# A change to a kernel

A Trainium2 kernel in Tile for eight cores. Each change is traced through the code before it is run; then its result is given, and at the end why.

## The inputs

From the reference program:

~~~python
kernel_name = 'mk_conv_attn_hybrid_d2_conv_nchw256_7828d5'
~~~

The reference program's inputs, by name, type and shape, before any split over the cores:

~~~text
x: bfloat16 [8, 256, 32, 32]
L0_conv_w_qkv: bfloat16 [256, 1536]
L0_conv_b_qkv: bfloat16 [1536]
L0_conv_w_out: bfloat16 [512, 256]
L0_conv_b_out: bfloat16 [256]
L1_attn_W: bfloat16 [256, 256]
L1_ffn_router_w: bfloat16 [8, 256]
L1_ffn_w1: bfloat16 [8, 256, 256]
L1_ffn_b1: bfloat16 [8, 256]
L1_ffn_w2: bfloat16 [8, 256, 256]
L1_ffn_b2: bfloat16 [8, 256]
~~~

## The kernel

This version passes the check below. Parts that the changes do not touch are left out, as marked.

~~~python
import concourse.bass as bass
import concourse.tile as tile
from concourse import mybir
from concourse.libnrt import PhysicalAddress, get_dma_mask_from_physical, logical_to_physical_core_id
F32 = mybir.dt.float32
BF16 = mybir.dt.bfloat16
ACTF = mybir.ActivationFunctionType
ALU = mybir.AluOpType
AX = mybir.AxisListType
GROUPS = [list(range(8))]
def input_shard_spec():
    return {"x": (("core_a", "core_b", "hbm"), None, None, None)}
def make_ident(nc, t):
    nc.gpsimd.memset(t, 0.0)
    nc.gpsimd.affine_select(
        out=t, in_=t, compare_op=ALU.not_equal, fill=1.0, base=0,
        pattern=[[-1, 128]], channel_multiplier=1,
    )
def kernel(tc, ins, outs):
    nc = tc.nc
    out = outs[0]
    x = ins["x"]
    w_qkv, b_qkv = ins["L0_conv_w_qkv"], ins["L0_conv_b_qkv"]
    w_out, b_out = ins["L0_conv_w_out"], ins["L0_conv_b_out"]
    W = ins["L1_attn_W"]
    rw, w1, b1, w2, b2 = (ins["L1_ffn_" + n] for n in ("router_w", "w1", "b1", "w2", "b2"))
    H = 8
    PE, ACT, DVE, POOL = (mybir.EngineType.PE, mybir.EngineType.Activation, mybir.EngineType.DVE, mybir.EngineType.Pool)
    with tc.tile_pool(name="const", bufs=1) as cp, \
         tc.tile_pool(name="ps", bufs=1, space=bass.MemoryType.PSUM) as pp:
        def big(n, dt=F32):
            return pp.tile([128, 4096 // (4 if dt == F32 else 2)], dt, name=n, tag="big", bufs=3)
        def mm(n, dt=F32):
            return pp.tile([128, 2048 // (4 if dt == F32 else 2)], dt, name=n, tag="mm", bufs=2)
        xT = cp.tile([128, 2, 1024], BF16, name="xT")
        wq = cp.tile([128, 2, 1536], BF16, name="wq")
        bq_st = cp.tile([128, 2, 64], BF16, name="bq_st")
        wz = cp.tile([128, 512], BF16, name="wz")
# ... lines 39 to 50 left out
        ident = cp.tile([128, 128], BF16, name="ident")
        make_ident(nc, ident[:])
        bv = cp.tile([128, 8, 64], BF16, name="bv")
        nc.gpsimd.dma_start(out=bv[:], in_=b_qkv.rearrange("(h t d) -> h t d", h=8, t=3)[:, 2, :].partition_broadcast(128))
        bo = cp.tile([128, 256], BF16, name="bo")
        nc.gpsimd.dma_start(out=bo[:], in_=b_out[:].partition_broadcast(128))
        wo = cp.tile([128, 8, 256], BF16, name="wo")
# ... lines 58 to 60 left out
        Wt = cp.tile([128, 2, 256], BF16, name="Wt")
        nc.sync.dma_start(out=Wt[:], in_=W.rearrange("(k p) d -> p k d", p=128))
        rb_st = cp.tile([128, 2, 256], BF16, name="rb_st")
# ... lines 64 to 66 left out
        b2t = cp.tile([128, 256], BF16, name="b2t")
        nc.gpsimd.memset(b2t[:], 0.0)
        nc.sync.dma_start(out=b2t[0:8, :], in_=b2[:])
        w1t = cp.tile([128, 8, 2, 256], BF16, name="w1t")
        w2t = cp.tile([128, 8, 2, 256], BF16, name="w2t")
# ... lines 72 to 74 left out
        neghalf = cp.tile([128, 8], F32, name="neghalf")
        nc.gpsimd.memset(neghalf[:], -0.5)
        rev = cp.tile([128, 4, 8], F32, name="rev")
        for e in range(8):
            nc.gpsimd.memset(rev[:, :, e:e + 1], float(8 - e))
        bqT = cp.tile([128, 24], F32, name="bqT")
        rbT = cp.tile([128, 2, 2, 8], BF16, name="rbT")
        b1T = cp.tile([128, 2, 8], F32, name="b1T")
        ones = cp.tile([128, 128], F32, name="ones")
        nc.gpsimd.memset(ones[:], 1.0)
        half = cp.tile([128, 1], F32, name="half")
        nc.gpsimd.memset(half[:], 0.5)
        ibo = cp.tile([128, 128], BF16, name="ibo")
        nc.gpsimd.memset(ibo[:], 1.0 / 128)
        cw = [cp.tile([128, 4, 128], BF16, name=f"cw{g}") for g in range(2)]
        for g in range(2):
            nc.gpsimd.memset(cw[g][:], 0.0)
        PIECES = [(0, 512, (0, 1)), (512, 256, (0, 1)), (768, 256, (0,)), (768, 256, (1,))]
        every = []
        for i, (_, ln, ds) in enumerate(PIECES):
            ev = cp.tile([128, 7, len(ds), ln], BF16, name=f"every{i}")
            nc.gpsimd.memset(ev[:], 0.0)
            every.append(ev)
        q_sb = cp.tile([128, 8, 512], BF16, name="q_sb")
        k_sb = cp.tile([128, 8, 1024], BF16, name="k_sb")
        v_sb = cp.tile([128, 8, 512], BF16, name="v_sb")
        resT = cp.tile([128, 8, 512], BF16, name="resT")
        Z = cp.tile([128, 9, 8], F32, name="Z")
        shift = cp.tile([128, 1], F32, name="shift")
        sched = tc.manual_schedule(engines={PE, ACT, DVE, POOL})
        sched.__enter__()
        def proj_q(h, on_act=False):
            ps = mm("psq")
            for kc in range(2):
# ... lines 109 to 115 left out
        def proj_k(h, hf):
            ps = mm("psk")
            for kc in range(2):
                for dup in range(2):
                    nc.tensor.matmul(ps[dup * 64:dup * 64 + 64, :], lhsT=wq5[:, kc, h, 1, :],
                                     rhs=xT[:, kc, hf * 512:hf * 512 + 512], start=kc == 0, stop=kc == 1)
            nc.vector.tensor_scalar(out=k_sb[:, h, hf * 512:hf * 512 + 512], in0=ps[:], scalar1=bqT[:, 3 * h + 1:3 * h + 2], scalar2=None, op0=ALU.add)
        def proj_v(jt):
            ps = mm("psv")
            for kc in range(2):
                nc.tensor.matmul(ps[:], lhsT=xT[:, kc, jt * 128:jt * 128 + 128], rhs=wq5[:, kc, :, 2, :], start=kc == 0, stop=kc == 1)
            nc.vector.tensor_tensor(out=v_sb[:, jt, :], in0=ps[:], in1=bv[:].rearrange("p h d -> p (h d)"), op=ALU.add)
        osum = {}
        def obank(c):
            t = osum[c // 2]
            o = (c % 2) * 256
            return (t[:, o:o + 256], t[:, 512 + o:512 + o + 256])
        def opre(p):
            t = osum[p] = big("osum")
            for hf in range(2):
                nc.tensor.matmul(t[:, hf * 512:hf * 512 + 512], lhsT=ibo[:], rhs=bo[:].unsqueeze(1).to_broadcast([128, 2, 256]), start=True, stop=False, skip_group_check=True)
            for c in (2 * p, 2 * p + 1):
                for hf in range(2):
                    nt = hf * 4 + c
                    for kc in range(2):
                        nc.tensor.matmul(obank(c)[hf][:, kc * 128:kc * 128 + 128], lhsT=xT[:, kc, nt * 128:nt * 128 + 128], rhs=ident[:], start=False, stop=False, skip_group_check=True)
        def oheads(p, hs):
            for c in (2 * p, 2 * p + 1):
                for h in hs:
                    for hf in range(2):
                        nc.tensor.matmul(obank(c)[hf], lhsT=resT[hf * 64:hf * 64 + 64, h, c * 128:c * 128 + 128], rhs=wo[hf * 64:hf * 64 + 64, h, :],
                                         start=False, stop=h == H - 1, skip_group_check=True)
        with tc.tile_pool(name="P", bufs=2) as Pp, tc.tile_pool(name="sm", bufs=2) as sp:
# ... lines 149 to 155 left out
            zjunk = sp.tile([128, 512], BF16, name="zjunk", bufs=1)
            by_dve = lambda h, jt: 1 <= h <= 6 and jt in (1, 2, 3, 4)
            def qk(s):
                h, jt = divmod(s, 8)
                if jt == 0:
                    Ps[h] = Pp.tile([128, 8, 1024], BF16, name="P")
                ps = sct[s] = big("pss")
                for hf in range(2):
                    nc.tensor.matmul(ps[:, hf * 512:hf * 512 + 512], lhsT=k_sb[hf * 64:hf * 64 + 64, h, jt * 128:jt * 128 + 128],
                                     rhs=q_sb[hf * 64:hf * 64 + 64, h, :], start=True, stop=True)
            def expo(s):
                h, jt = divmod(s, 8)
                acc = {} if by_dve(h, jt) else dict(accum_out=Z[:, h, jt:jt + 1])
                nc.scalar.activation(out=Ps[h][:, jt, :], in_=sct[s][:], func=ACTF.Exp, scale=0.125, **acc)
            def zsum(s):
                h, jt = divmod(s, 8)
                if by_dve(h, jt):
                    nc.vector.tensor_tensor_reduce(out=zjunk[:], in0=Ps[h][:, jt, 0:512], in1=Ps[h][:, jt, 512:1024], scale=1.0, scalar=0.0,
                                                   op0=ALU.add, op1=ALU.add, accum_out=Z[:, h, jt:jt + 1])
            def pv_scale(h):
                rz = sp.tile([128, 8], F32, name="rz")
                nc.vector.reciprocal(rz[:], Z[:, h, :])
                vs = sp.tile([128, 8, 64], BF16, name="vs")
                nc.vector.tensor_tensor(out=vs[:], in0=v_sb[:, :, h * 64:h * 64 + 64], in1=rz[:].unsqueeze(2).to_broadcast([128, 8, 64]), op=ALU.mult)
                pvs[h] = [vs, None]
            def pv_mm(h, jt, src=None):
                vs = pvs[h][0]
                if jt == 0:
                    pvs[h][1] = mm("pspv")
                acc = pvs[h][1]
                P = src if src is not None else Ps[h]
                for hf in range(2):
                    nc.tensor.matmul(acc[hf * 64:hf * 64 + 64, :], lhsT=vs[:, jt, :], rhs=P[:, jt, hf * 512:hf * 512 + 512],
                                     start=jt == 0, stop=jt == 7)
            def pv_out(h, parts=1):
                n = 512 // parts
                for i in range(parts):
                    nc.vector.tensor_copy(resT[:, h, i * n:i * n + n], pvs[h][1][:, i * n:i * n + n])
            def pv_one(h, jt):
                if jt == 0:
                    pvs[h] = [sp.tile([128, 8, 64], BF16, name="vs"), None]
                vs = pvs[h][0]
                rz = sp.tile([128, 1], F32, name="rz1")
                nc.vector.reciprocal(rz[:], Z[:, h, jt:jt + 1])
                nc.vector.tensor_scalar(out=vs[:, jt, :], in0=v_sb[:, jt, h * 64:h * 64 + 64], scalar1=rz[:], scalar2=None, op0=ALU.mult)
                pv_mm(h, jt)
            def l1_shift():
                sq = sp.tile([128, 512], F32, name="sq", bufs=1)
                wf = Wt[:].rearrange("p k d -> p (k d)")
                nc.gpsimd.tensor_tensor(out=sq[:], in0=wf, in1=wf, op=ALU.mult)
                ssq = sp.tile([128, 1], F32, name="ssq")
                nc.vector.tensor_reduce(out=ssq[:], in_=sq[:], axis=AX.X, op=ALU.add)
                ps = mm("pssq")
                nc.tensor.matmul(ps[:, 0:1], lhsT=ones[:], rhs=ssq[:], start=True, stop=True)
                tot = sp.tile([128, 1], F32, name="tot")
                nc.vector.tensor_copy(tot[:], ps[:, 0:1])
                root = sp.tile([128, 1], F32, name="root")
                nc.gpsimd.tensor_tensor(out=root[:], in0=tot[:], in1=half[:], op=ALU.pow)
                nc.gpsimd.tensor_scalar(out=shift[:], in0=root[:], scalar1=-3.2, scalar2=0.0, op0=ALU.mult, op1=ALU.add)
            def stage_small():
                tp = mm("tps", BF16)
                for i in range(2):
                    for k in range(2):
                        j = i * 2 + k
                        nc.tensor.transpose(tp[:, j * 128:j * 128 + 128], rb_st[:, i, k * 128:k * 128 + 128], ident[:])
                tpv = tp[:, 0:512].rearrange("p (i k e) -> p i k e", i=2, k=2)
                nc.vector.tensor_copy(rbT[:], tpv[:, :, :, 0:8])
                nc.vector.tensor_copy(b1T[:], tpv[:, 1, :, 0:8])
            proj_q(0, on_act=True)
            proj_k(0, 0)
            qk(0)
# ... lines 227 to 229 left out
            VJ = {1: [0], 2: [1], 3: [2, 3], 4: [4], 5: [5], 6: [6], 7: [7]}
            for s in range(64):
# ... lines 232 to 239 left out
                if h == 0:
                    for j in VJ.get(jt, []):
                        proj_v(j)
                if h > 0:
                    if jt == 1:
                        pv_scale(h - 1)
                    if jt == (3 if h < 7 else 2):
                        for j in range(4):
                            pv_mm(h - 1, j)
                    if jt == (5 if h < 7 else 3):
                        for j in range(4, 8):
                            pv_mm(h - 1, j)
                        pv_out(h - 1)
                if h == 3 and jt == 7:
                    l1_shift()
                if h == 4 and jt == 7:
                    stage_small()
                if s >= 2:
                    zsum(s - 2)
                if s + 3 < 64:
                    qk(s + 3)
                if h == 7:
                    if jt == 4:
                        for j in range(4):
                            pv_one(7, j)
                    if jt == 5:
                        pv_one(7, 4)
                    if jt == 6:
                        pv_one(7, 5)
                        opre(0)
                        oheads(0, range(7))
                    if jt == 7:
                        pv_one(7, 6)
                        opre(1)
                        pv_one(7, 7)
                        pv_out(7, parts=2)
                        oheads(0, [7])
                        oheads(1, range(8))
        lp = tc.alloc_tile_pool(name="late", bufs=1, reuse_waits="tile")
        t1 = lp.tile([128, 8, 256], F32, name="t1")
        t2 = t1
        xn = lp.tile([128, 8, 258], BF16, name="xn")
        nc.gpsimd.memset(xn[:, :, 256:258], 1.0)
        xnT = lp.tile([128, 2, 1024], BF16, name="xnT")
        zT = lp.tile([128, 2, 1024], BF16, name="zT")
        PT = lp.tile([128, 8, 1024], BF16, name="PT")
        xn2T = [lp.tile([128, 2, 512], BF16, name=f"xn2T{g}") for g in range(2)]
        u = lp.tile([128, 8, 256], BF16, name="u")
        st1 = lp.tile([128, 8, 2], F32, name="st1")
        rs1 = lp.tile([128, 8], F32, name="rs1")
        nm1 = lp.tile([128, 8], F32, name="nm1")
        st2 = lp.tile([128, 8, 2], F32, name="st2")
        rs2 = lp.tile([128, 8], F32, name="rs2")
        nm2 = lp.tile([128, 8], F32, name="nm2")
        RZ = lp.tile([128, 8], F32, name="RZ")
        ge = [lp.tile([128, 2, 512], BF16, name=f"ge{e}") for e in range(8)]
        cbc = [lp.tile([128, 8, 512], BF16, name=f"cbc{g}") for g in range(2)]
        cT = [lp.tile([128, 512], BF16, name=f"cT{g}") for g in range(2)]
        ob = [lp.tile([128, len(ds), ln], BF16, name=f"ob{i}") for i, (_, ln, ds) in enumerate(PIECES)]
        flag = lp.tile([1, 1], mybir.dt.int32, name="flag")
        with tc.tile_pool(name="wk", bufs=2) as wp, tc.tile_pool(name="sm1", bufs=4) as sp, \
             tc.tile_pool(name="dr", bufs=1, space=bass.MemoryType.DRAM) as dp:
            cd = [dp.tile([8, 512], BF16, name=f"cd{g}") for g in range(2)]
            def stats(src, st, nt):
                b6 = sp.tile([128, 6], F32, name="b6")
                nc.vector.bn_stats(b6[:], src)
                nc.vector.bn_aggr(st[:, nt, :], b6[:])
            def rstd(st, rs, nm, sl, eps):
                ve = sp.tile([128, 2], F32, name="ve")
                nc.gpsimd.tensor_scalar(out=ve[:], in0=st[:, sl, 1], scalar1=eps, scalar2=0.0, op0=ALU.add, op1=ALU.add)
                nc.gpsimd.tensor_tensor(out=rs[:, sl], in0=ve[:], in1=neghalf[:, 0:2], op=ALU.pow)
                ng = sp.tile([128, 2], F32, name="ng")
                nc.gpsimd.tensor_scalar(out=ng[:], in0=st[:, sl, 0], scalar1=-1.0, scalar2=0.0, op0=ALU.mult, op1=ALU.add)
                nc.gpsimd.tensor_tensor(out=nm[:, sl], in0=ng[:], in1=rs[:, sl], op=ALU.mult)
            def norm_a(dst, src, nm, rs, nt):
                nc.scalar.activation(out=dst, in_=src, func=ACTF.Identity, bias=nm[:, nt:nt + 1], scale=rs[:, nt:nt + 1])
            def norm_v(dst, src, st, rs, nt):
                nc.vector.tensor_scalar(out=dst, in0=src, scalar1=st[:, nt, 0:1], scalar2=rs[:, nt:nt + 1], op0=ALU.subtract, op1=ALU.mult)
            def pos(nt):
                return (nt % 4) * 2 + nt // 4
            def nat(j):
                return (j % 2) * 4 + j // 2
            def mid():
                for c in range(4):
                    for hf in range(2):
                        stats(obank(c)[hf], st1, hf * 4 + c)
                    rstd(st1, rs1, nm1, slice(c, 8, 4), 1e-5)
                tpa = big("tpa", BF16)
                def tview(c):
                    o = (c % 2) * 1024 + (c // 2) * 512
                    return tpa[:, o:o + 512]
                def xnorm(c, vec):
                    for hf in range(2):
                        nt = hf * 4 + c
                        if hf in vec:
                            norm_v(xn[:, nt, 0:256], obank(c)[hf], st1, rs1, nt)
                        else:
                            norm_a(xn[:, nt, 0:256], obank(c)[hf], nm1, rs1, nt)
                def trans(c):
                    for hf in range(2):
                        for k in range(2):
                            nc.tensor.transpose(tview(c)[:, (k * 2 + hf) * 128:(k * 2 + hf) * 128 + 128], xn[:, hf * 4 + c, k * 128:k * 128 + 128], ident[:])
                def tevac(c, eng):
                    o, i = xnT[:, :, c * 256:c * 256 + 256], tview(c).rearrange("p (k n) -> p k n", k=2)
                    if eng == "a":
                        nc.scalar.copy(out=o, in_=i)
                    else:
                        nc.vector.tensor_copy(o, i)
                def zproj(c):
                    zp = mm("zp")
                    for d in range(2):
                        for k in range(2):
                            nc.tensor.matmul(zp[:, d * 256:d * 256 + 256], lhsT=Wt[:, k, d * 128:d * 128 + 128], rhs=xnT[:, k, c * 256:c * 256 + 256], start=k == 0 and d == 0, stop=k == 1 and d == 1, skip_group_check=True)
                    nc.scalar.copy(out=zT[:, :, c * 256:c * 256 + 256], in_=zp[:].rearrange("p (d n) -> p d n", d=2))
                xnorm(0, ())
                trans(0)
                tevac(0, "a")
                xnorm(1, (1,))
                trans(1)
                zproj(0)
                tevac(1, "v")
                xnorm(2, (1,))
                trans(2)
                zproj(1)
                tevac(2, "v")
                xnorm(3, (1,))
                trans(3)
                zproj(2)
                tevac(3, "v")
                zproj(3)
                for p in range(2):
                    for hf in range(2):
                        n0 = hf * 4 + 2 * p
                        nc.vector.tensor_copy(t1[:, n0:n0 + 2, :], osum[p][:, hf * 512:hf * 512 + 512].rearrange("p (a n) -> p a n", a=2))
            ys = {}
            def y_mm(nt, js):
                for j in js:
                    nc.tensor.matmul(ys[nt], lhsT=PT[:, j, pos(nt) * 128:pos(nt) * 128 + 128], rhs=xn[:, nat(j), 0:257], start=j == 0, stop=j == 7)
            def y_alloc(which):
                if which == 0:
                    for nt in range(2):
                        ys[nt] = mm("psy")[:, 0:257]
                nts = {0: (2, 3), 1: (4, 5), 2: (6, 7)}[which]
                t = big("psyb")
                for i, nt in enumerate(nts):
                    ys[nt] = t[:, i * 512:i * 512 + 257]
            def l1_fast():
                for j in range(8):
                    S = big("S")
                    for hf in range(2):
                        for k in range(2):
                            nc.tensor.matmul(S[:, hf * 512:hf * 512 + 512], lhsT=zT[:, k, j * 128:j * 128 + 128], rhs=xnT[:, k, hf * 512:hf * 512 + 512], start=k == 0, stop=k == 1)
                    nc.scalar.activation(out=PT[:, j, :], in_=S[:], func=ACTF.Exp, bias=shift[:])
                    if j == 1:
                        y_alloc(0)
                    if j >= 1:
                        for nt in range(4):
                            y_mm(nt, [j - 1])
                y_alloc(1)
                y_mm(4, range(7))
                for nt in range(4):
                    y_mm(nt, [7])
                y_mm(4, [7])
            def l1_out(nt):
                y = ys[nt]
                nc.vector.reciprocal(RZ[:, nt:nt + 1], y[:, 256:257])
                nc.vector.scalar_tensor_tensor(out=t2[:, nt, :], in0=y[:, 0:256], scalar=RZ[:, nt:nt + 1], in1=t1[:, nt, :], op0=ALU.mult, op1=ALU.add)
                stats(t2[:, nt, :], st2, nt)
                if nt % 2 == 1:
                    rstd(st2, rs2, nm2, slice(nt - 1, nt + 1), 1e-5)
            xbs = {}
            def norm2(nt, act):
                xb = xbs[nt] = wp.tile([128, 256], BF16, name="xb", bufs=4)
                if act:
                    norm_a(xb[:], t2[:, nt, :], nm2, rs2, nt)
                else:
                    norm_v(xb[:], t2[:, nt, :], st2, rs2, nt)
                nc.gpsimd.tensor_tensor(out=u[:, nt, :], in0=t2[:, nt, :], in1=xb[:], op=ALU.add)
            def trans2(n0, act):
                g, i0 = n0 // 4, n0 % 4
                tp = mm("tpx2", BF16)
                for i in range(2):
                    for k in range(2):
                        nc.tensor.transpose(tp[:, (k * 2 + i) * 128:(k * 2 + i) * 128 + 128], xbs[n0 + i][:, k * 128:k * 128 + 128], ident[:])
                o, s = xn2T[g][:, :, i0 * 128:i0 * 128 + 256], tp[:, 0:512].rearrange("p (k n) -> p k n", k=2)
                if act:
                    nc.scalar.copy(out=o, in_=s)
                else:
                    nc.vector.tensor_copy(o, s)
            B3 = [128, 4, 8]
            def bc(t):
                return t.unsqueeze(2).to_broadcast(B3)
            rt = {}
            def router_a(g):
                ps = mm("psl")
                for i in range(4):
                    for k in range(2):
                        nc.tensor.matmul(ps[:, i * 8:i * 8 + 8], lhsT=xn2T[g][:, k, i * 128:i * 128 + 128], rhs=rbT[:, 0, k, :], start=(i == 0 and k == 0), stop=(i == 3 and k == 1), skip_group_check=True)
                psv = ps[:, 0:32].rearrange("p (t e) -> p t e", t=4)
                m4 = sp.tile([128, 4], F32, name="m4")
                d = sp.tile(B3, F32, name="d")
                nc.vector.tensor_reduce(out=m4[:], in_=psv, axis=AX.X, op=ALU.max)
                nc.vector.tensor_tensor(out=d[:], in0=psv, in1=bc(m4[:]), op=ALU.subtract)
                rt[g] = d
            def router_b(g):
                d = rt[g]
                th = sp.tile(B3, F32, name="th")
                nc.scalar.activation(out=th[:], in_=d[:], func=ACTF.Tanh, scale=0.5)
                key = sp.tile(B3, F32, name="key")
                nc.vector.scalar_tensor_tensor(out=key[:], in0=rev[:], scalar=2e-6, in1=d[:], op0=ALU.mult, op1=ALU.add)
                v8 = sp.tile(B3, F32, name="v8")
                for i in range(4):
                    nc.vector.max(out=v8[:, i, :], in_=key[:, i, :])
                den = sp.tile(B3, F32, name="den")
                nc.vector.tensor_scalar(out=den[:], in0=th[:], scalar1=-1.0, scalar2=1.0, op0=ALU.mult, op1=ALU.add)
                sel = sp.tile(B3, F32, name="sel")
                nc.vector.tensor_tensor(out=sel[:], in0=key[:], in1=v8[:, :, 1:2].to_broadcast(B3), op=ALU.is_ge)
                nc.vector.reciprocal(den[:], den[:])
                E = sp.tile(B3, F32, name="E")
                nc.vector.scalar_tensor_tensor(out=E[:], in0=th[:], scalar=1.0, in1=den[:], op0=ALU.add, op1=ALU.mult)
                s4 = sp.tile([128, 4], F32, name="s4")
                nc.vector.tensor_tensor(out=sel[:], in0=sel[:], in1=E[:], op=ALU.mult)
                nc.vector.tensor_reduce(out=s4[:], in_=E[:], axis=AX.X, op=ALU.add)
                dn = sp.tile([128, 4], F32, name="dn")
                nc.vector.tensor_reduce(out=dn[:], in_=sel[:], axis=AX.X, op=ALU.add)
                nc.vector.scalar_tensor_tensor(out=dn[:], in0=s4[:], scalar=1e-12, in1=dn[:], op0=ALU.mult, op1=ALU.max)
                nc.vector.reciprocal(dn[:], dn[:])
                nc.vector.tensor_tensor(out=cw[g][:, :, 0:8], in0=sel[:], in1=bc(dn[:]), op=ALU.mult)
            def router_c(g):
                tp = mm("tpc", BF16)
                for i in range(4):
                    nc.tensor.transpose(tp[:, i * 128:i * 128 + 128], cw[g][:, i, :], ident[:])
                nc.vector.tensor_copy(cT[g][:], tp[:, 0:512])
                nc.sync.dma_start(out=cd[g][:], in_=cT[g][0:8, :])
                nc.sync.dma_start(out=cbc[g][:, 0:4], in_=cd[g][0:4, :].partition_broadcast(128))
                nc.sync.dma_start(out=cbc[g][:, 4:8], in_=cd[g][4:8, :].partition_broadcast(128))
            def up(g, e):
                hp = big("hp")
                for f in range(2):
                    for k in range(2):
                        nc.tensor.matmul(hp[:, f * 512:f * 512 + 512], lhsT=w1t[:, e, k, f * 128:f * 128 + 128], rhs=xn2T[g][:, k, :], start=k == 0, stop=k == 1)
                for f in range(2):
                    nc.scalar.activation(out=ge[e][:, f, :], in_=hp[:, f * 512:f * 512 + 512], func=ACTF.Gelu, bias=b1T[:, f, e:e + 1])
            def scale(g, e):
                nc.vector.tensor_tensor(out=ge[e][:], in0=ge[e][:], in1=cbc[g][:, e, :].unsqueeze(1).to_broadcast([128, 2, 512]), op=ALU.mult)
            def down(q, e, dst, first):
                for d, ps in dst:
                    for f in range(2):
                        nc.tensor.matmul(ps, lhsT=w2t[:, e, f, d * 128:d * 128 + 128], rhs=ge[e][:, f, q * 256:q * 256 + 256],
                                         start=(e == 0 and f == 0 and d == first), stop=False, skip_group_check=True)
            def finish(g, q, dst):
                for d, ps in dst:
                    for i in range(2):
                        nt = g * 4 + q * 2 + i
                        nc.tensor.matmul(ps[:, i * 128:i * 128 + 128], lhsT=u[:, nt, d * 128:d * 128 + 128], rhs=ident[:], start=False, stop=False, skip_group_check=True)
                    nc.tensor.matmul(ps, lhsT=b2t[:, d * 128:d * 128 + 128], rhs=cT[g][:, q * 256:q * 256 + 256], start=False, stop=True, skip_group_check=True)
            def tail():
                l1_out(0)
                l1_out(1)
                l1_out(2)
                l1_out(3)
                norm2(0, True)
                norm2(1, True)
                y_mm(5, range(8))
                y_alloc(2)
                y_mm(6, range(8))
                trans2(0, True)
                norm2(2, True)
                norm2(3, True)
                l1_out(4)
                l1_out(5)
                y_mm(7, range(8))
                trans2(2, True)
                l1_out(6)
                l1_out(7)
                router_a(0)
                up(0, 0)
                router_b(0)
                norm2(4, False)
                norm2(5, False)
                up(0, 1)
                trans2(4, False)
                norm2(6, False)
                norm2(7, False)
                up(0, 2)
                router_c(0)
                trans2(6, False)
                up(0, 3)
                router_a(1)
                up(0, 4)
                router_b(1)
                up(0, 5)
                up(0, 6)
                router_c(1)
                up(0, 7)
            def check():
                f4 = sp.tile([128, 8], F32, name="f4", bufs=1)
                zf = Z[:, 0:8].rearrange("p a b -> p (a b)")
                nc.vector.tensor_reduce(out=f4[:, 0:1], in_=zf, axis=AX.X, op=ALU.max)
                nc.vector.tensor_reduce(out=f4[:, 1:2], in_=zf, axis=AX.X, op=ALU.min)
                nc.vector.tensor_reduce(out=f4[:, 2:3], in_=RZ[:], axis=AX.X, op=ALU.max)
                nc.vector.tensor_reduce(out=f4[:, 3:4], in_=RZ[:], axis=AX.X, op=ALU.min)
                nc.vector.tensor_scalar(out=f4[:, 4:5], in0=f4[:, 0:1], scalar1=1e33, scalar2=None, op0=ALU.is_gt)
                nc.vector.scalar_tensor_tensor(out=f4[:, 5:6], in0=f4[:, 1:2], scalar=1e-26, in1=f4[:, 4:5], op0=ALU.is_lt, op1=ALU.max)
                nc.vector.scalar_tensor_tensor(out=f4[:, 6:7], in0=f4[:, 2:3], scalar=1e26, in1=f4[:, 5:6], op0=ALU.is_gt, op1=ALU.max)
                nc.vector.scalar_tensor_tensor(out=f4[:, 7:8], in0=f4[:, 3:4], scalar=1e-33, in1=f4[:, 6:7], op0=ALU.is_lt, op1=ALU.max)
                ps = mm("psf")
                nc.tensor.matmul(ps[0:1, 0:1], lhsT=f4[:, 7:8], rhs=ones[:, 0:1], start=True, stop=True)
                nc.vector.tensor_copy(flag[:], ps[0:1, 0:1])
            def l0_safe():
                for h in range(H):
                    nmx = sp.tile([128, 8], F32, name="nmx")
                    for jt in range(8):
                        S = big("S0")
                        for hf in range(2):
                            nc.tensor.matmul(S[:, hf * 512:hf * 512 + 512], lhsT=k_sb[hf * 64:hf * 64 + 64, h, jt * 128:jt * 128 + 128],
                                             rhs=q_sb[hf * 64:hf * 64 + 64, h, :], start=True, stop=True)
                        nc.vector.tensor_reduce(out=nmx[:, jt:jt + 1], in_=S[:], axis=AX.X, op=ALU.max)
                        nc.vector.tensor_scalar(out=nmx[:, jt:jt + 1], in0=nmx[:, jt:jt + 1], scalar1=-0.125, scalar2=None, op0=ALU.mult)
                        nc.scalar.activation(out=PT[:, jt, :], in_=S[:], func=ACTF.Exp, scale=0.125, bias=nmx[:, jt:jt + 1], accum_out=Z[:, h, jt:jt + 1])
                    rz = sp.tile([128, 8], F32, name="rzs")
                    nc.vector.reciprocal(rz[:], Z[:, h, :])
                    vs = wp.tile([128, 8, 64], BF16, name="vss", bufs=1)
                    nc.vector.tensor_tensor(out=vs[:], in0=v_sb[:, :, h * 64:h * 64 + 64], in1=rz[:].unsqueeze(2).to_broadcast([128, 8, 64]), op=ALU.mult)
                    pvs[h] = [vs, None]
                    for jt in range(8):
                        pv_mm(h, jt, PT)
                    pv_out(h)
            def l1_safe():
                for j in range(8):
                    S = big("S1")
                    for hf in range(2):
                        for k in range(2):
                            nc.tensor.matmul(S[:, hf * 512:hf * 512 + 512], lhsT=xnT[:, k, j * 128:j * 128 + 128], rhs=zT[:, k, hf * 512:hf * 512 + 512], start=k == 0, stop=k == 1)
                    nmx = sp.tile([128, 1], F32, name="nmx1")
                    nc.vector.tensor_reduce(out=nmx[:], in_=S[:], axis=AX.X, op=ALU.max)
                    nc.vector.tensor_scalar(out=nmx[:], in0=nmx[:], scalar1=-1.0, scalar2=None, op0=ALU.mult)
                    Pn = wp.tile([128, 1024], BF16, name="Pn", bufs=1)
                    nc.scalar.activation(out=Pn[:], in_=S[:], func=ACTF.Exp, bias=nmx[:])
                    tp = mm("tpp", BF16)
                    for m in range(8):
                        nc.tensor.transpose(tp[:, m * 128:m * 128 + 128], Pn[:, m * 128:m * 128 + 128], ident[:])
                    nc.vector.tensor_copy(PT[:, :, j * 128:j * 128 + 128], tp[:].rearrange("p (m n) -> p m n", m=8))
                y_alloc(0)
                y_alloc(1)
                for nt in range(5):
                    y_mm(nt, range(8))
            mid()
            l1_fast()
            tail()
            check()
            sched.__exit__(None, None, None)
            rv = nc.values_load(flag[0:1, 0:1], min_val=0, max_val=128)
            with tc.If(rv != 0, preferred_fallthrough_block=False):
                l0_safe()
                for p in range(2):
                    opre(p)
                    oheads(p, range(8))
                mid()
                l1_safe()
                tail()
            ov = out.rearrange("b (d p) h w -> p b d (h w)", p=128)
            with tc.collective(replica_groups=GROUPS, shared_outs=[ev[:] for ev in every], sems=len(PIECES)) as tcc:
                def send(i):
                    n0, ln, ds = PIECES[i]
                    for arm in tc.SwitchCoreId([mybir.EngineType.Pool]):
                        rank = arm.logical % 8
                        base = arm.logical - rank
                        me = arm.pa.phys
                        if rank == 0:
                            total = 0
                            for r in range(1, 8):
                                src = logical_to_physical_core_id(base + r, arm.node_id_4, trn_type="TRN2")
                                total += bin(get_dma_mask_from_physical(src, me)).count("1")
                            tcc.wait_entry_barrier(synchronizes=[every[i][:]])
                            tcc.wait_inc(tcc.sems[i], total, acquire=[every[i][:]])
                        else:
                            dst = logical_to_physical_core_id(base, arm.node_id_4, trn_type="TRN2")
                            pa = PhysicalAddress.from_phys(dst, node_id=arm.node_id_4)
                            tcc.remote_dma(
                                every[i][:, rank - 1], ob[i][:],
                                remote_sem=tcc.sems[i], pid=pa.pnc, routing_id=pa.rid,
                                dma_engine_mask=get_dma_mask_from_physical(me, dst),
                            )
                    for j, d in enumerate(ds):
                        eng = nc.sync if d == 0 else nc.scalar
                        eng.dma_start(out=ov[:, 0, d, n0:n0 + ln], in_=ob[i][:, j, :])
                        eng.dma_start(out=ov[:, 1:8, d, n0:n0 + ln], in_=every[i][:, :, j, :])
# ... lines 628 to 662 left out
~~~

## The check

Each version is built for the chip and then run in the instruction-level simulator with its race detector on. The run must end, and the outputs must be finite and agree with the reference within bounds. A version can fail by a data race, a semaphore race, a deadlock, NaN or inf, wrong values, a read of memory that it has not written, or a refusal by the build. The simulator fills memory that was never written with NaN and refuses most reads of bytes that still belong to an earlier tile. Tile gives a tile its slot at its first write; tiles of one tag take their slots in the order in which the code first writes them, while other ready work may be reordered; a deadlock over slots is found when the kernel is built.

## Change 1, to the kernel above

~~~diff
--- before.py
+++ after.py
@@ -191,27 +191,33 @@
                 n = 512 // parts
                 for i in range(parts):
                     nc.vector.tensor_copy(resT[:, h, i * n:i * n + n], pvs[h][1][:, i * n:i * n + n])
-            def pv_one(h, jt):
-                if jt == 0:
+            def pv_few(h, j0, j1):
+                if j0 == 0:
                     pvs[h] = [sp.tile([128, 8, 64], BF16, name="vs"), None]
-                vs = pvs[h][0]
-                rz = sp.tile([128, 1], F32, name="rz1")
-                nc.vector.reciprocal(rz[:], Z[:, h, jt:jt + 1])
-                nc.vector.tensor_scalar(out=vs[:, jt, :], in0=v_sb[:, jt, h * 64:h * 64 + 64], scalar1=rz[:], scalar2=None, op0=ALU.mult)
-                pv_mm(h, jt)
-            def l1_shift():
-                sq = sp.tile([128, 512], F32, name="sq", bufs=1)
-                wf = Wt[:].rearrange("p k d -> p (k d)")
-                nc.gpsimd.tensor_tensor(out=sq[:], in0=wf, in1=wf, op=ALU.mult)
-                ssq = sp.tile([128, 1], F32, name="ssq")
-                nc.vector.tensor_reduce(out=ssq[:], in_=sq[:], axis=AX.X, op=ALU.add)
-                ps = mm("pssq")
-                nc.tensor.matmul(ps[:, 0:1], lhsT=ones[:], rhs=ssq[:], start=True, stop=True)
-                tot = sp.tile([128, 1], F32, name="tot")
-                nc.vector.tensor_copy(tot[:], ps[:, 0:1])
-                root = sp.tile([128, 1], F32, name="root")
-                nc.gpsimd.tensor_tensor(out=root[:], in0=tot[:], in1=half[:], op=ALU.pow)
-                nc.gpsimd.tensor_scalar(out=shift[:], in0=root[:], scalar1=-3.2, scalar2=0.0, op0=ALU.mult, op1=ALU.add)
+                vs, n = pvs[h][0], j1 - j0
+                rz = sp.tile([128, 8], F32, name="rz")
+                nc.vector.reciprocal(rz[:, 0:n], Z[:, h, j0:j1])
+                nc.vector.tensor_tensor(out=vs[:, j0:j1], in0=v_sb[:, j0:j1, h * 64:h * 64 + 64], in1=rz[:, 0:n].unsqueeze(2).to_broadcast([128, n, 64]), op=ALU.mult)
+                for j in range(j0, j1):
+                    pv_mm(h, j)
+            shf = {}
+            def l1_shift(step):
+                if step == 0:
+                    sq = sp.tile([128, 512], F32, name="sq", bufs=1)
+                    wf = Wt[:].rearrange("p k d -> p (k d)")
+                    nc.gpsimd.tensor_tensor(out=sq[:], in0=wf, in1=wf, op=ALU.mult)
+                    shf["sq"] = sq
+                if step == 1:
+                    ssq = shf["ssq"] = sp.tile([128, 1], F32, name="ssq")
+                    nc.vector.tensor_reduce(out=ssq[:], in_=shf["sq"][:], axis=AX.X, op=ALU.add)
+                if step == 2:
+                    ps = mm("pssq")
+                    nc.tensor.matmul(ps[:, 0:1], lhsT=ones[:], rhs=shf["ssq"][:], start=True, stop=True)
+                    tot = sp.tile([128, 1], F32, name="tot")
+                    nc.vector.tensor_copy(tot[:], ps[:, 0:1])
+                    root = sp.tile([128, 1], F32, name="root")
+                    nc.gpsimd.tensor_tensor(out=root[:], in0=tot[:], in1=half[:], op=ALU.pow)
+                    nc.gpsimd.tensor_scalar(out=shift[:], in0=root[:], scalar1=-3.2, scalar2=0.0, op0=ALU.mult, op1=ALU.add)
             def stage_small():
                 tp = mm("tps", BF16)
                 for i in range(2):
@@ -240,41 +246,59 @@
                 if h == 0:
                     for j in VJ.get(jt, []):
                         proj_v(j)
-                if h > 0:
+                if 0 < h < 7:
                     if jt == 1:
                         pv_scale(h - 1)
-                    if jt == (3 if h < 7 else 2):
+                    if jt == 3:
                         for j in range(4):
                             pv_mm(h - 1, j)
-                    if jt == (5 if h < 7 else 3):
+                    if jt == 5:
                         for j in range(4, 8):
                             pv_mm(h - 1, j)
                         pv_out(h - 1)
-                if h == 3 and jt == 7:
-                    l1_shift()
-                if h == 4 and jt == 7:
+                if s == 30:
+                    l1_shift(0)
+                if s == 33:
+                    l1_shift(1)
+                if s == 38:
+                    l1_shift(2)
+                if s == 46:
                     stage_small()
                 if s >= 2:
                     zsum(s - 2)
-                if s + 3 < 64:
+                if h < 7 and s + 3 < 59:
                     qk(s + 3)
                 if h == 7:
+                    if jt == 0:
+                        opre(0)
+                    elif jt < 6:
+                        qk(s + 2)
+                    if jt == 1:
+                        pv_scale(6)
+                        oheads(0, [0, 1, 2])
+                    if jt == 2:
+                        for j in range(4):
+                            pv_mm(6, j)
+                    if jt == 3:
+                        for j in range(4, 8):
+                            pv_mm(6, j)
+                        pv_out(6)
                     if jt == 4:
-                        for j in range(4):
-                            pv_one(7, j)
+                        oheads(0, [3, 4, 5])
                     if jt == 5:
-                        pv_one(7, 4)
+                        pv_few(7, 0, 4)
                     if jt == 6:
-                        pv_one(7, 5)
-                        opre(0)
-                        oheads(0, range(7))
+                        oheads(0, [6])
+                        pv_few(7, 4, 5)
                     if jt == 7:
-                        pv_one(7, 6)
+                        pv_few(7, 5, 6)
                         opre(1)
-                        pv_one(7, 7)
+                        pv_few(7, 6, 7)
+                        oheads(1, [0])
+                        pv_few(7, 7, 8)
                         pv_out(7, parts=2)
                         oheads(0, [7])
-                        oheads(1, range(8))
+                        oheads(1, range(1, 8))
         lp = tc.alloc_tile_pool(name="late", bufs=1, reuse_waits="tile")
         t1 = lp.tile([128, 8, 256], F32, name="t1")
         t2 = t1
@@ -300,16 +324,12 @@
         with tc.tile_pool(name="wk", bufs=2) as wp, tc.tile_pool(name="sm1", bufs=4) as sp, \
              tc.tile_pool(name="dr", bufs=1, space=bass.MemoryType.DRAM) as dp:
             cd = [dp.tile([8, 512], BF16, name=f"cd{g}") for g in range(2)]
-            def stats(src, st, nt):
-                b6 = sp.tile([128, 6], F32, name="b6")
-                nc.vector.bn_stats(b6[:], src)
-                nc.vector.bn_aggr(st[:, nt, :], b6[:])
             def rstd(st, rs, nm, sl, eps):
                 ve = sp.tile([128, 2], F32, name="ve")
                 nc.gpsimd.tensor_scalar(out=ve[:], in0=st[:, sl, 1], scalar1=eps, scalar2=0.0, op0=ALU.add, op1=ALU.add)
-                nc.gpsimd.tensor_tensor(out=rs[:, sl], in0=ve[:], in1=neghalf[:, 0:2], op=ALU.pow)
                 ng = sp.tile([128, 2], F32, name="ng")
                 nc.gpsimd.tensor_scalar(out=ng[:], in0=st[:, sl, 0], scalar1=-1.0, scalar2=0.0, op0=ALU.mult, op1=ALU.add)
+                nc.gpsimd.tensor_tensor(out=rs[:, sl], in0=ve[:], in1=neghalf[:, 0:2], op=ALU.pow)
                 nc.gpsimd.tensor_tensor(out=nm[:, sl], in0=ng[:], in1=rs[:, sl], op=ALU.mult)
             def norm_a(dst, src, nm, rs, nt):
                 nc.scalar.activation(out=dst, in_=src, func=ACTF.Identity, bias=nm[:, nt:nt + 1], scale=rs[:, nt:nt + 1])
@@ -319,58 +339,50 @@
                 return (nt % 4) * 2 + nt // 4
             def nat(j):
                 return (j % 2) * 4 + j // 2
+            def stats2(srcs, st, nts):
+                b6 = [sp.tile([128, 6], F32, name="b6") for _ in srcs]
+                for t, src in zip(b6, srcs):
+                    nc.vector.bn_stats(t[:], src)
+                for t, nt in zip(b6, nts):
+                    nc.vector.bn_aggr(st[:, nt, :], t[:])
             def mid():
+                zps = [mm("zp"), mm("zp")]
+                for i in range(5):
+                    nc.tensor.matmul(zps[0][:], lhsT=wz[:, 0:128], rhs=wz[:], start=True, stop=True)
                 for c in range(4):
-                    for hf in range(2):
-                        stats(obank(c)[hf], st1, hf * 4 + c)
+                    stats2(obank(c), st1, (c, c + 4))
                     rstd(st1, rs1, nm1, slice(c, 8, 4), 1e-5)
                 tpa = big("tpa", BF16)
                 def tview(c):
                     o = (c % 2) * 1024 + (c // 2) * 512
                     return tpa[:, o:o + 512]
-                def xnorm(c, vec):
+                def xnorm(c):
                     for hf in range(2):
                         nt = hf * 4 + c
-                        if hf in vec:
-                            norm_v(xn[:, nt, 0:256], obank(c)[hf], st1, rs1, nt)
-                        else:
-                            norm_a(xn[:, nt, 0:256], obank(c)[hf], nm1, rs1, nt)
+                        norm_a(xn[:, nt, 0:256], obank(c)[hf], nm1, rs1, nt)
                 def trans(c):
                     for hf in range(2):
                         for k in range(2):
                             nc.tensor.transpose(tview(c)[:, (k * 2 + hf) * 128:(k * 2 + hf) * 128 + 128], xn[:, hf * 4 + c, k * 128:k * 128 + 128], ident[:])
-                def tevac(c, eng):
-                    o, i = xnT[:, :, c * 256:c * 256 + 256], tview(c).rearrange("p (k n) -> p k n", k=2)
-                    if eng == "a":
-                        nc.scalar.copy(out=o, in_=i)
-                    else:
-                        nc.vector.tensor_copy(o, i)
+                    nc.vector.tensor_copy(xnT[:, :, c * 256:c * 256 + 256], tview(c).rearrange("p (k n) -> p k n", k=2))
                 def zproj(c):
-                    zp = mm("zp")
+                    zp = zps[c]
                     for d in range(2):
                         for k in range(2):
                             nc.tensor.matmul(zp[:, d * 256:d * 256 + 256], lhsT=Wt[:, k, d * 128:d * 128 + 128], rhs=xnT[:, k, c * 256:c * 256 + 256], start=k == 0 and d == 0, stop=k == 1 and d == 1, skip_group_check=True)
-                    nc.scalar.copy(out=zT[:, :, c * 256:c * 256 + 256], in_=zp[:].rearrange("p (d n) -> p d n", d=2))
-                xnorm(0, ())
-                trans(0)
-                tevac(0, "a")
-                xnorm(1, (1,))
-                trans(1)
-                zproj(0)
-                tevac(1, "v")
-                xnorm(2, (1,))
-                trans(2)
-                zproj(1)
-                tevac(2, "v")
-                xnorm(3, (1,))
-                trans(3)
-                zproj(2)
-                tevac(3, "v")
+                    nc.vector.tensor_copy(zT[:, :, c * 256:c * 256 + 256], zp[:].rearrange("p (d n) -> p d n", d=2))
+                    if c < 2:
+                        zps.append(mm("zp"))
+                for c in range(4):
+                    xnorm(c)
+                    trans(c)
+                    if c:
+                        zproj(c - 1)
                 zproj(3)
                 for p in range(2):
                     for hf in range(2):
                         n0 = hf * 4 + 2 * p
-                        nc.vector.tensor_copy(t1[:, n0:n0 + 2, :], osum[p][:, hf * 512:hf * 512 + 512].rearrange("p (a n) -> p a n", a=2))
+                        nc.scalar.copy(out=t1[:, n0:n0 + 2, :], in_=osum[p][:, hf * 512:hf * 512 + 512].rearrange("p (a n) -> p a n", a=2))
             ys = {}
             def y_mm(nt, js):
                 for j in js:
@@ -400,21 +412,23 @@
                 for nt in range(4):
                     y_mm(nt, [7])
                 y_mm(4, [7])
-            def l1_out(nt):
-                y = ys[nt]
-                nc.vector.reciprocal(RZ[:, nt:nt + 1], y[:, 256:257])
-                nc.vector.scalar_tensor_tensor(out=t2[:, nt, :], in0=y[:, 0:256], scalar=RZ[:, nt:nt + 1], in1=t1[:, nt, :], op0=ALU.mult, op1=ALU.add)
-                stats(t2[:, nt, :], st2, nt)
-                if nt % 2 == 1:
-                    rstd(st2, rs2, nm2, slice(nt - 1, nt + 1), 1e-5)
-            xbs = {}
+            def l1_out(n0):
+                nts = (n0, n0 + 1)
+                for nt in nts:
+                    nc.vector.reciprocal(RZ[:, nt:nt + 1], ys[nt][:, 256:257])
+                for nt in nts:
+                    nc.vector.scalar_tensor_tensor(out=t2[:, nt, :], in0=ys[nt][:, 0:256], scalar=RZ[:, nt:nt + 1], in1=t1[:, nt, :], op0=ALU.mult, op1=ALU.add)
+                stats2([t2[:, nt, :] for nt in nts], st2, nts)
+                rstd(st2, rs2, nm2, slice(n0, n0 + 2), 1e-5)
+            def resid(nt):
+                nc.gpsimd.tensor_tensor(out=u[:, nt, :], in0=t2[:, nt, :], in1=xbs[nt][:], op=ALU.add)
+            xbs = [lp.tile([128, 256], BF16, name=f"xb{nt}") for nt in range(8)]
             def norm2(nt, act):
-                xb = xbs[nt] = wp.tile([128, 256], BF16, name="xb", bufs=4)
+                xb = xbs[nt]
                 if act:
                     norm_a(xb[:], t2[:, nt, :], nm2, rs2, nt)
                 else:
                     norm_v(xb[:], t2[:, nt, :], st2, rs2, nt)
-                nc.gpsimd.tensor_tensor(out=u[:, nt, :], in0=t2[:, nt, :], in1=xb[:], op=ALU.add)
             def trans2(n0, act):
                 g, i0 = n0 // 4, n0 % 4
                 tp = mm("tpx2", BF16)
@@ -473,8 +487,8 @@
                 nc.sync.dma_start(out=cd[g][:], in_=cT[g][0:8, :])
                 nc.sync.dma_start(out=cbc[g][:, 0:4], in_=cd[g][0:4, :].partition_broadcast(128))
                 nc.sync.dma_start(out=cbc[g][:, 4:8], in_=cd[g][4:8, :].partition_broadcast(128))
-            def up(g, e):
-                hp = big("hp")
+            def up(g, e, hp_tile=None):
+                hp = hp_tile if hp_tile is not None else big("hp")
                 for f in range(2):
                     for k in range(2):
                         nc.tensor.matmul(hp[:, f * 512:f * 512 + 512], lhsT=w1t[:, e, k, f * 128:f * 128 + 128], rhs=xn2T[g][:, k, :], start=k == 0, stop=k == 1)
@@ -493,56 +507,48 @@
                         nt = g * 4 + q * 2 + i
                         nc.tensor.matmul(ps[:, i * 128:i * 128 + 128], lhsT=u[:, nt, d * 128:d * 128 + 128], rhs=ident[:], start=False, stop=False, skip_group_check=True)
                     nc.tensor.matmul(ps, lhsT=b2t[:, d * 128:d * 128 + 128], rhs=cT[g][:, q * 256:q * 256 + 256], start=False, stop=True, skip_group_check=True)
-            def tail():
+            def tail(cb=None, cc=None):
                 l1_out(0)
-                l1_out(1)
                 l1_out(2)
-                l1_out(3)
                 norm2(0, True)
                 norm2(1, True)
                 y_mm(5, range(8))
                 y_alloc(2)
                 y_mm(6, range(8))
+                y_mm(7, range(8))
                 trans2(0, True)
                 norm2(2, True)
                 norm2(3, True)
                 l1_out(4)
-                l1_out(5)
-                y_mm(7, range(8))
+                hp = big("hp")
+                for i in range(4):
+                    nc.tensor.matmul(hp[:, 0:512], lhsT=wz[:, 0:128], rhs=wz[:], start=True, stop=True)
                 trans2(2, True)
+                router_a(0)
+                up(0, 0, hp)
                 l1_out(6)
-                l1_out(7)
-                router_a(0)
-                up(0, 0)
+                if cb:
+                    cb()
                 router_b(0)
+                up(0, 1)
+                if cc:
+                    cc()
                 norm2(4, False)
                 norm2(5, False)
-                up(0, 1)
                 trans2(4, False)
-                norm2(6, False)
-                norm2(7, False)
                 up(0, 2)
-                router_c(0)
-                trans2(6, False)
-                up(0, 3)
-                router_a(1)
-                up(0, 4)
-                router_b(1)
-                up(0, 5)
-                up(0, 6)
-                router_c(1)
-                up(0, 7)
-            def check():
-                f4 = sp.tile([128, 8], F32, name="f4", bufs=1)
+            def check_a():
                 zf = Z[:, 0:8].rearrange("p a b -> p (a b)")
                 nc.vector.tensor_reduce(out=f4[:, 0:1], in_=zf, axis=AX.X, op=ALU.max)
                 nc.vector.tensor_reduce(out=f4[:, 1:2], in_=zf, axis=AX.X, op=ALU.min)
+                nc.vector.tensor_scalar(out=f4[:, 4:5], in0=f4[:, 0:1], scalar1=1e33, scalar2=None, op0=ALU.is_gt)
+                nc.vector.scalar_tensor_tensor(out=f4[:, 5:6], in0=f4[:, 1:2], scalar=1e-26, in1=f4[:, 4:5], op0=ALU.is_lt, op1=ALU.max)
+            def check_b():
                 nc.vector.tensor_reduce(out=f4[:, 2:3], in_=RZ[:], axis=AX.X, op=ALU.max)
                 nc.vector.tensor_reduce(out=f4[:, 3:4], in_=RZ[:], axis=AX.X, op=ALU.min)
-                nc.vector.tensor_scalar(out=f4[:, 4:5], in0=f4[:, 0:1], scalar1=1e33, scalar2=None, op0=ALU.is_gt)
-                nc.vector.scalar_tensor_tensor(out=f4[:, 5:6], in0=f4[:, 1:2], scalar=1e-26, in1=f4[:, 4:5], op0=ALU.is_lt, op1=ALU.max)
                 nc.vector.scalar_tensor_tensor(out=f4[:, 6:7], in0=f4[:, 2:3], scalar=1e26, in1=f4[:, 5:6], op0=ALU.is_gt, op1=ALU.max)
                 nc.vector.scalar_tensor_tensor(out=f4[:, 7:8], in0=f4[:, 3:4], scalar=1e-33, in1=f4[:, 6:7], op0=ALU.is_lt, op1=ALU.max)
+            def check_c():
                 ps = mm("psf")
                 nc.tensor.matmul(ps[0:1, 0:1], lhsT=f4[:, 7:8], rhs=ones[:, 0:1], start=True, stop=True)
                 nc.vector.tensor_copy(flag[:], ps[0:1, 0:1])
@@ -584,11 +590,11 @@
                 y_alloc(1)
                 for nt in range(5):
                     y_mm(nt, range(8))
+            f4 = lp.tile([128, 8], F32, name="f4")
             mid()
+            check_a()
             l1_fast()
-            tail()
-            check()
-            sched.__exit__(None, None, None)
+            tail(check_b, check_c)
             rv = nc.values_load(flag[0:1, 0:1], min_val=0, max_val=128)
             with tc.If(rv != 0, preferred_fallthrough_block=False):
                 l0_safe()
@@ -598,6 +604,23 @@
                 mid()
                 l1_safe()
                 tail()
+            for nt in range(4):
+                resid(nt)
+            router_c(0)
+            norm2(6, False)
+            norm2(7, False)
+            up(0, 3)
+            trans2(6, False)
+            up(0, 4)
+            router_a(1)
+            up(0, 5)
+            router_b(1)
+            for nt in range(4, 8):
+                resid(nt)
+            up(0, 6)
+            up(0, 7)
+            router_c(1)
+            sched.__exit__(None, None, None)
             ov = out.rearrange("b (d p) h w -> p b d (h w)", p=128)
             with tc.collective(replica_groups=GROUPS, shared_outs=[ev[:] for ev in every], sems=len(PIECES)) as tcc:
                 def send(i):
~~~

### Trace

1. Hunks in order.
 - `pv_one` becomes `pv_few(h, j0, j1)`: tags `vs` and `rz`, `Z[:, 7, j0:j1]`. `l1_shift` becomes three steps handing `sq` and `ssq` through `shf`.
 - Main loop: head 7 gets its own order. `opre(0)` moves to s=56, `qk` runs at s+2, `stage_small` moves to s=46. Tags `big` (3 slots of 2 banks) and `mm` (2 slots of 1 bank).
 - `stats` becomes `stats2`; `rstd` is reordered.
 - `mid`: a `zps` list, five filler matmuls from `wz`, all norms on ACT, evacuations on DVE, `t1` copies on ACT.
 - `l1_out` takes pairs; `resid` is split from `norm2`; `xbs` become eight tiles in `late`.
 - `up` takes an optional tile. `tail` is shortened, with callbacks.
 - `check` is split in three; `f4` moves to `late`.
 - The rest of the tail goes after `tc.If`, and `sched.__exit__` after that.

2. `big` slots in head 7. At s=55 the last general call is `qk(58)`, since `s + 3 < 59`. Head 7 then calls `qk(s + 2)` for jt 1 to 5, giving 59 to 63, so no score tile is skipped or repeated. Call the slots A, B, C holding 56, 57, 58. `opre(0)` at s=56 needs A, freed by `expo(56)`. 59 takes B after `expo(57)`, 60 takes C after `expo(58)`, 61 takes B, 62 C, 63 B. `opre(1)` at s=63 takes C after `expo(62)`; `tpa` takes B after `expo(63)`. Could `expo(s)` stand later than these calls? Its call is among the omitted loop lines. The old `qk(s + 3)` already needed tile s's slot with three buffers, in manual order, and that version passes, so the place of `expo(s)` serves that line. The same placement serves the new calls.

3. `mm` slots in the loop. `pspv(6)` is first written at s=58 and freed by `pv_out(6)` at s=59. `pspv(7)` starts at s=61. `pssq` at s=38 is jt 6 of head 4, after `pv_out(3)` at jt 5, and `tot` empties it. `tps` at s=46 is jt 6 of head 5, likewise after `pv_out(4)`. No printed holder spans two further requests.

4. `pv_few` data. (7,0,4) at s=61 reads Z columns written by `expo(56)` to `expo(59)`. (7,4,5) at s=62 needs `expo(60)`; the single columns at s=63 need 61, 62 and 63. With n=1 the broadcast is `[128, 1, 64]`, matching `vs[:, 4:5]`. `by_dve` excludes head 7, so ACT fills every one of these columns. `pv_scale(6)` at s=57 follows `zsum(52)`, issued at s=54. `vs` has two buffers, and `vs(5)` was last read in head 6.

5. `oheads` sources. Heads 0 to 2 at s=57 and 3 to 5 at s=60: `pv_out(5)` was at s=53. Head 6 at s=62 follows `pv_out(6)` at s=59, and head 7 follows `pv_out(7, parts=2)`. For p=1, `[0]` and `range(1, 8)` cover eight heads once. Does splitting the accumulation lose partial sums? `opre` starts each 512-column bank once, and everything later uses `start=False`. The Trainium skill's PSUM page ties the clearing of written bits to a first-flag matmul in the same bank and quadrant; the `pv` and `qk` matmuls between are in other tiles' banks. The sums survive.

6. `l1_shift`: `sq` on Pool at s=30, `ssq` on DVE at s=33, matmul at s=38, then `shift`; its reader is `l1_fast`. `rbT` and `b1T` from s=46 are first read in `tail`. Producers come first throughout.

7. `mid`. `zps[1]` is requested early but gets its slot at `zproj(1)`. The first writes run `zps[0]`, 1, 2, 3. `zps[0]` takes a free slot, `zps[1]` the one `pv_out(7)` frees, `zps[2]` the one emptied by `zproj(0)`, `zps[3]` that of `zproj(1)`. Indices: appends at c=0 and c=1 provide 2 and 3. Do the fillers corrupt `zproj(0)`? They set bits in the bank, but `start=k == 0 and d == 0` clears the whole bank's bits, and the d=1 half then overwrites on its first pass. Who writes `wz`? It was allocated before the change; its writer is in omitted lines, so this is not decided here.

8. `mid`, engine orders. DVE runs eight `bn_stats`/`bn_aggr` pairs, then evacuates trans 0, trans 1, zp 0, trans 2, zp 1, trans 3, zp 2, zp 3. PE runs trans 0, trans 1, zp 0, trans 2 and so on. `trans(2)` reuses bank 0 of `tpa` (c%2) and waits for the first evacuation, already issued. ACT has eight norms, then four `t1` copies; these free `osum` before ACT reaches the first S exponential. ACT and DVE both read `osum` banks; bank tracking orders them as written. `b6` uses two of four buffers per call. No cycle forms.

9. `tail` slots. `ys[0]` and `ys[1]` hold both `mm` slots until `l1_out(0)`, which stands before `trans2(0)`. `psyb` for 6 and 7 takes S7's slot after its exponential. `hp` needs the 2/3 tile, emptied by `l1_out(2)`, printed earlier. `up(0,1)` needs the 4/5 tile, emptied by `l1_out(4)`. `y_mm(7)` is now before `l1_out(6)` and before `trans2(0)`, and reads only `PT` and `xn`. The filler in `hp[:, 0:512]` is overwritten by `up(0, 0, hp)` with `start=k == 0`; the other half is written by f=1. `router_a(0)` follows both `trans2` copies on ACT, whose inputs come from DVE work issued earlier.

10. Checks. `check_a` reads all of Z after the loop. `check_b` runs after `l1_out(6)`, so `RZ` columns 0 to 7 exist. `f4` columns 4 to 7 chain in order. `check_c` allocates `psf` after `up(0, 1)` and writes `flag` before `values_load`. In the fallback, `tail()` has no callbacks.

11. Crossing the If. Which tiles does the code after it read? `xbs` 0 to 5, `t2`, `st2`, `rs2`, `cw[0]`, `xn2T`, `u`, `ge` 0 to 2 are single `late` or `const` tiles written on both paths. `rt[0]` is consumed inside `tail`; `rt[1]` is made afterwards. `osum` and `ys` are not used afterwards in the printed code. So no branch-only tile escapes. `norm2(6)` and `norm2(7)` read statistics from `l1_out(6)`; `resid(0..5)` read `xbs` 0 to 5 from `tail`; `resid(6)` and `resid(7)` follow their norms. `trans2(6)` completes `xn2T[1]` before `router_a(1)`.

12. The If body is now inside the manual schedule. Does its program order lock? `l0_safe`: PE S, DVE max, ACT exponential, each freeing its slot; then `pspv`, emptied by `pv_out`. `osum` 0 and 1 plus `tpa` fill `big`; `l1_safe`'s S can take `tpa`'s, and the `t1` copies precede its exponentials. `Pn` has one buffer, freed by the transposes before the next write. Its `tail` repeats step 9. Order is sound; whether the builder accepts a branch inside a manual schedule is not shown by the code.

13. Space. `xbs` adds 8 × 512 = 4096 bytes and removes 4 × 512, so +2048. Printed `const` is about 109.5 KB, `late` about 88.5 KB, `wk` and `sm1` about 8 KB: near 206,000 of about 212,800 bytes. Omitted lines prevent an exact total, and growth is small. Late requests to an earlier-opened pool already occur: `Pp.tile` is called after `sp` opens.

14. Names: `stats`, `pv_one` and `check` have no printed callers left. `f4` and `xbs` are bound before `mid()` is called.

15. Weighing. No wrong index, lost producer or slot cycle was found. The riskiest new access is `opre(0)` at s=56, which leaves scores two slots; it is closed by `qk(s + 2)` behind `expo(s)`. The remaining doubt is the branch inside the manual schedule, and SBUF space behind it. The forecast is a pass.

Verdict before the run: it passes the check (chance of passing: 77 in 100).

### Result

The version passed the check.

## Why change 1 passed

A near version read memory that it had not written, or went out of bounds:

~~~text
concourse.bass_interp.WorkerFailure: Worker process crashed during simulation: 1 (exit code 1), 2 (exit code 1), 3 (exit code 1), 4 (exit code 1), 5 (exit code 1), 6 (exit code 1), 7 (exit code 1), 8 (exit code 1)
Worker 1 raised RuntimeError: Attempt to read data for sbuf tensor xb_2419 (id: 217) accessed memory that's uninitialized
(The other workers' errors are in this exception's `raised`, and on stderr.)
~~~

From that version to this one:

~~~diff
--- before.py
+++ after.py
@@ -423,7 +423,7 @@
             def resid(nt):
                 nc.gpsimd.tensor_tensor(out=u[:, nt, :], in0=t2[:, nt, :], in1=xbs[nt][:], op=ALU.add)
-            xbs = {}
+            xbs = [lp.tile([128, 256], BF16, name=f"xb{nt}") for nt in range(8)]
             def norm2(nt, act):
-                xb = xbs[nt] = wp.tile([128, 256], BF16, name="xb", bufs=8)
+                xb = xbs[nt]
                 if act:
                     norm_a(xb[:], t2[:, nt, :], nm2, rs2, nt)
~~~

The easiest place to break is `xbs` across `tc.If`. `tail` calls `norm2` for tiles 0 to 5 on the main path, and again inside `with tc.If(rv != 0, ...)`. The reader `resid(nt)` now stands after the If.

In the near version `xb = xbs[nt] = wp.tile(...)` made a new tile at each call. Building the branch body therefore rebound `xbs[0]` to `xbs[5]` to the branch's tiles. The build runs that Python whether or not the branch is taken at run time. The `resid` calls for 0 to 5 then read tiles that only the branch writes. When the branch is skipped those tiles are unwritten, which fits "sbuf tensor xb_2419 ... accessed memory that's uninitialized". The message names the tensor but not the reader. Of the printed readers of `xbs`, each `trans2` reads tiles that `norm2` wrote on the same path, so only a `resid` call behind a skipped branch can read an unwritten one.

This version has `xbs = [lp.tile([128, 256], BF16, name=f"xb{nt}") for nt in range(8)]`, and `norm2` only looks up `xbs[nt]`. The main path writes tiles 0 to 5 before the If, and the branch rewrites the same tiles. Tiles 6 and 7 are written after it, before their `resid`. The rule comes from the code; the message confirms the failure it prevents.

On a chip. No chip run of this version is shown, and a pass in the simulator leaves that open.

The trace in hindsight. Step 11 decided it: "So no branch-only tile escapes". Its list is false for `u`, which it counts among tiles "written on both paths": `tail` no longer calls `resid`, so `u` is written only after the If. Step 10's "`check_a` reads all of Z" is also too wide: it reads `Z[:, 0:8]`, eight of the nine rows. Step 9 is false in "whose inputs come from DVE work issued earlier": the `trans2(0)` and `trans2(2)` copies read PE transposes of `xbs` tiles 0 to 3, which `norm2(..., True)` writes on ACT. Step 15 calls `opre(0)` "The riskiest new access"; the near run shows it was `resid` reading `xbs` after the If. Steps 2 and 7 rested on left-out lines, the place of `expo` and the writer of `wz`; the pass is consistent with both. The result settles step 12's doubt, a branch inside the manual schedule, and step 13's space sum for this build. The fallback branch itself is not shown to have run.

To carry over. When a reader moves behind a run-time branch, check that each tile handle it uses was not rebound while the branch body was built; a tile allocated once and written on the main path stays valid.
